# A change to a kernel

A Trainium2 kernel in raw Bass. Each change is traced through the code before it is run; then its result is given, and at the end why.

## The kernel

This version passes the check below. Parts that the changes do not touch are left out, as marked.

~~~python
from contextlib import ExitStack
import concourse.bass as bass
from concourse import mybir
F32 = mybir.dt.float32
F32R = mybir.dt.float32r
I32 = mybir.dt.int32
U32 = mybir.dt.uint32
ALU = mybir.AluOpType
ACT = mybir.ActivationFunctionType
AX = mybir.AxisListType
P = 128
B, NQ, D = 8, 512, 256
# ... lines 13 to 15 left out
KT = NK // P
# ... lines 17 to 19 left out
NP = H0 // 2
# ... lines 21 to 27 left out
QD = 32
# ... lines 29 to 36 left out
class Pair:
    def __init__(self, b, p, half, parity):
        self.g = b * NP + p
        self.p = p
        self.set = parity
        self.loads = b * (NP // 2) + half + 1
def pair(b, p):
# ... lines 44 to 49 stand in the diff
    dve.wait_ge(s_ln, before + 4)
    nc.vector.memset(veps, 0.0).then_inc(s_ln, 1)
    for qt in range(QT):
        nc.vector.bn_aggr(mv[:, qt, :], stats[:, qt, :]).then_inc(s_ln, 1)
    dve.wait_ge(s_ln, before + 9)
    nc.vector.tensor_scalar(veps, mv[:, :, 1], EPS, None, ALU.add).then_inc(s_ln, 1)
def scale_rows(nc, dve, xb, mv, rstd, xn, s_rstd, count, s_done):
    dve.wait_ge(s_rstd, count)
    for qt in range(QT):
        nc.vector.tensor_scalar(xn[:, qt, :], xb[qt], mv[:, qt, 0:1], rstd[:, qt:qt + 1],
                                ALU.subtract, ALU.mult).then_inc(s_done, 1)
def normalise_rows(nc, dve, xb, stats, mv, veps, rstd, xn, s_ln, s_rstd, b, count):
    row_statistics(nc, dve, xb, stats, mv, veps[:], s_ln, 14 * b)
    scale_rows(nc, dve, xb, mv, rstd, xn, s_rstd, count, s_ln)
def first_attention(nc, ident, ident_r, ones, mhalf, d, wk_parts, ctx_parts, x_next):
    with ExitStack() as ctx:
# ... lines 66 to 82 left out
        stats = sb("stats", [P, QT, 6])
        mv = sb("mv", [P, QT, 2])
        veps = sb("veps", [P, QT])
        rstd = sb("rstd", [P, QT])
        xn = sb("xn", [P, QT, D])
# ... lines 88 to 113 left out
        s_wh = sem("weights_high")
# ... lines 115 to 118 left out
        s_cs = sem("ctx_parts_stored")
        s_xin = sem("x_in")
# ... lines 121 to 126 left out
        s_ln = sem("ln_steps")
        s_rstd = sem("rstd")
        s_bias = sem("bias_added")
        s_tr = sem("transposed")
        s_xnT = sem("xnT_ready")
        s_vps = sem("v_projected")
        s_va = sem("v_kept_by_act")
        s_vd = sem("v_kept_by_dve")
        s_kq = sem("kq_projected")
        s_hi = sem("kq_split_hi")
        s_lo = sem("kq_split_lo")
# ... lines 138 to 168 left out
        def _(sp):
# ... lines 170 to 173 left out
            def load_w(pr, col):
                u = pr.set
                sp.dma_start(wq[:, u], d["wq"][bass.ds(col, 1)].rearrange("a (c k) n -> k (a c) n", k=P)
                             ).then_inc(s_w[u], 16)
                sp.dma_start(wk[:, u, :, :].bitcast(F32),
                             wk_parts[bass.ds(col, 1), :, :, :].rearrange("a p c n -> p (a c) n")
                             ).then_inc(s_w[u], 16)
# ... lines 181 to 183 left out
            def stack(nx, loading=None):
                u = nx.set
                heads = (slice(0, HD0), slice(HD0, P))
                def move(dst, src):
# ... lines 188 to 193 stand in the diff
                for hd in range(2):
                    move(q_hl[heads[0], u, hd, :], qz[heads[hd], hd, :])
                    move(q_hm[heads[0], u, hd, :], qz[heads[hd], hd, :])
                sp.wait_ge(s_lo, 3 * nx.g + 2)
                for hd in range(2):
                    move(q_hl[heads[1], u, hd, :], ql_n[heads[hd], :])
                sp.wait_ge(s_hi, 3 * nx.g + 3)
                for hd in range(2):
                    move(k_hh[heads[0], u, hd, :], kh_n[heads[hd], :])
                    move(k_hh[heads[1], u, hd, :], kh_n[heads[hd], :])
                sp.wait_ge(s_lo, 3 * nx.g + 3)
                for hd in range(2):
                    move(k_lm[heads[0], u, hd, :], kl_n[heads[hd], :])
            def load_context(b):
                sp.dma_start(ctx_raw[:, 0, :], d["ctxT"][bass.ds(b, 1), 0:P, :].rearrange("a k n -> k (a n)")
                             ).then_inc(s_ctx, 16)
                sp.dma_start(ctx_raw[0:DC1, 1, :],
                             d["ctxT"][bass.ds(b, 1), P:DC, :].rearrange("a k n -> k (a n)")
                             ).then_inc(s_ctx, 16)
# ... lines 213 to 215 left out
            def batch(b, first, last):
                if not last:
                    sp.wait_ge(s_cl, 2 * (b + 1))
                    sp.dma_start(x_in[:], x_view[:, bass.ds((b + 1) * QT, QT), :]).then_inc(s_xin, 16)
                sp.wait_ge(s_cl, 2 * (b + 1))
                for c, part in enumerate((ctx_high, ctx_low, ctx_tail)):
                    sp.dma_start(ctx_parts[bass.ds(b, 1), :, c, :].rearrange("a p k -> p (a k)"),
                                 part[:].bitcast(F32)).then_inc(s_cs, 16)
                sp.wait_ge(s_va, KT // 2 * (b + 1))
# ... lines 225 to 248 stand in the diff
            sp.dma_start(raw_k[:, 0, :].rearrange("p (a n) -> p a n", a=NP),
                         d["wk"][:, 0:P, :].rearrange("a k n -> k a n")).then_inc(s_raw, 16)
            sp.dma_start(raw_k[0:DC1, 1, :].rearrange("p (a n) -> p a n", a=NP),
# ... lines 252 to 254 left out
            sp.wait_ge(s_wh, 6)
# ... lines 256 to 259 left out
                             pieces_k[:, c, :].bitcast(F32).rearrange("p (a n) -> p a n", a=NP)
                             ).then_inc(s_ws, 16)
            sp.wait_ge(s_ws, 64)
# ... lines 263 to 270 stand in the diff
            batch(B - 1, False, True)
            store(B - 1)
            sp.wait_ge(s_xs, 16 * B)
            sp.wait_ge(s_cs, 48 * B)
        @block.tensor
        def _(pe):
            def turn_queries(b):
                pe.wait_ge(s_ln, 14 * (b + 1))
                for c in range(DCH):
                    for qt in range(QT):
                        mm = pe.transpose(ps_m[:, c, qt * P:(qt + 1) * P], xn[:, qt, c * P:(c + 1) * P],
                                          ident[:])
                mm.then_inc(s_tr, 1)
            def project_k(pr):
                u = pr.set
                for n in range(2):
                    keys = slice(n * 512, (n + 1) * 512)
                    for context, piece, rows in ctx_weights:
                        mm = pe.matmul(ps_m[:, n, :], wk[0:rows, u, piece, :], context[:, keys],
                                       start=(piece == 0 and context is ctx_weights[0][0]), stop=(piece == 3))
                    mm.then_inc(s_kq, 1)
            def project_q(pr):
# ... lines 293 to 297 left out
                pe.matmul(ps_x[:], wq[:, u, 1, :], xnT[:, 1, :], start=False, stop=True).then_inc(s_kq, 1)
            def max_scores(pr, c):
                hd, qt, n = c // (MS // 2), c // 2 % QT, c % 2
                if c == 0:
                    pe.wait_ge(s_lo, 3 * pr.g + 3)
                elif c >= 2:
# ... lines 304 to 306 left out
            def max_rows(pr):
# ... lines 308 to 310 left out
                if isinstance(pr.g, int) and pr.g == 0:
                    pe.wait_ge(s_lo, 2)
                elif not (isinstance(pr.g, int) and pr.g == 1):
# ... lines 314 to 318 left out
            def scores(pr, t, among=None):
# ... lines 320 to 328 left out
                if among is not None:
# ... lines 330 to 343 left out
            def denominators(pr, nx, nn):
                if nn is not None:
                    pe.wait_ge(s_lo, 3 * nn.g + 2)
                elif nx is not None:
# ... lines 348 to 355 left out
            def attend(pr, nx, nn, turned=None):
                todo = [(nx, c) for c in range(MS)] if nx is not None else []
                def maxima(count):
                    for _ in range(min(count, len(todo))):
                        max_scores(*todo.pop(0))
# ... lines 361 to 372 stand in the diff
                pe.wait_ge(s_vp[pr.set], 16 * pr.loads)
                pe.wait_ge(s_oraw, pr.g)
                probs_v(pr, 0)
                probs_v(pr, 1)
                maxima(2)
                for t in (3, 4, 5):
                    scores(pr, t, among())
                    maxima(1)
                probs_v(pr, 2)
                probs_v(pr, 3)
                maxima(2)
                scores(pr, 6, among())
                maxima(1)
                assert not todo
# ... lines 387 to 395 stand in the diff
                    project_k(nn)
                probs_v(pr, KT - 2)
                probs_v(pr, KT - 1)
                denominators(pr, nx, nn)
            def project_v(b, t):
                if t >= 2:
                    pe.wait_ge(s_va if t % 2 == 0 else s_vd, KT // 2 * b + t // 2)
                for n in range(2):
                    cols = slice(n * 512, (n + 1) * 512)
                    for context, piece, rows in ctx_weights:
                        mm = pe.matmul(ps_t[t % 2][:, n, :], context[:, t * P:(t + 1) * P], wv[0:rows, piece, cols],
                                       start=(piece == 0 and context is ctx_weights[0][0]), stop=(piece == 3))
                mm.then_inc(s_vps, 1)
            def project_out(b):
                pe.wait_ge(s_ot, NP * (b + 1))
                for qt in range(QT):
                    for hp in range(NP):
                        mm = pe.matmul(out_banks[qt][:, 0:D], oT[:, hp, qt * P:(qt + 1) * P],
                                       wout[:, hp, :], start=(hp == 0), stop=(hp == NP - 1))
# ... lines 415 to 427 stand in the diff
                else:
                    attend(pair(b, NP - 2), pair(b, NP - 1), pair(b + 1, 0), turned=b + 1)
                    attend(pair(b, NP - 1), pair(b + 1, 0), pair(b + 1, 1))
                    for t in range(KT):
# ... lines 432 to 448 stand in the diff
                    max_scores(first, c)
            max_rows(first)
            project_q(pair(0, 1))
# ... lines 452 to 457 stand in the diff
        @block.scalar
        def _(act):
            def exps(pr, t):
# ... lines 461 to 465 left out
            def split_high_k(nx):
                act.wait_ge(s_kq, 3 * nx.g + 3)
                nc.scalar.copy(kh_n[:], ps_m[:].rearrange("p a n -> p (a n)")).then_inc(s_hi, 1)
            def split_high_q(nx):
                act.wait_ge(s_kq, 3 * nx.g + 1)
                if not (isinstance(nx.g, int) and nx.g == 0):
                    act.wait_ge(s_stk, STACKS * nx.g)
                for hd in range(2):
                    rows = slice(hd * HD0, (hd + 1) * HD0)
                    nc.scalar.copy(qz[rows, hd, :], ps_x[rows, :]).then_inc(s_hi, 1)
# ... lines 476 to 483 left out
            def split_context_high(b, c):
                act.wait_ge(s_ctx, 32 * (b + 1))
                if c == 0:
                    out, whole = ctx_high[:], ctx_raw[:, 0, :]
                else:
                    out, whole = ctx_tail[0:DC1, :], ctx_raw[0:DC1, 1, :]
                nc.scalar.copy(out, whole).then_inc(s_ch, 1)
# ... lines 491 to 506 stand in the diff
                keep_o(pr)
            def keep_turned(b):
                act.wait_ge(s_tr, b + 1)
                nc.scalar.copy(xnT[:], ps_m[:]).then_inc(s_xnT, 1)
            def keep_v(b, t):
# ... lines 512 to 522 stand in the diff
                else:
                    attend(pair(b, NP - 2), pair(b, NP - 1), pair(b + 1, 0), turned=b + 1)
                    attend(pair(b, NP - 1), pair(b + 1, 0), pair(b + 1, 1))
                    act.wait_ge(s_vp[0], 16 * (NP // 2) * (b + 1))
# ... lines 527 to 537 left out
            for c in range(2):
                split_context_high(0, c)
            act.wait_ge(s_raw, 64)
            for whole, high, second, _low in split_tasks():
                nc.scalar.copy(high, whole).then_inc(s_wh, 1)
                if second is not None:
                    nc.scalar.copy(second, whole).then_inc(s_wh, 1)
            keep_turned(0)
# ... lines 546 to 557 left out
            with act.Fori(0, B - 1) as b:
# ... lines 559 to 561 left out
        def _(dve):
            rows = [x_in[:, qt, :] for qt in range(QT)]
            first_rows = [x_res[:, qt, :] for qt in range(QT)]
            def split_context_low(b, c):
                dve.wait_ge(s_ch, 2 * b + c + 1)
                if c == 0:
                    low, whole, high = ctx_low[:], ctx_raw[:, 0, :], ctx_high[:]
                else:
                    low, whole, high = ctx_tail[DC1:P, :], ctx_raw[0:DC1, 1, :], ctx_tail[0:DC1, :]
                nc.vector.tensor_tensor(low, whole, high, ALU.subtract).then_inc(s_cl, 1)
            def split_low(nx):
                for hd in range(2):
                    dve.wait_ge(s_hi, 3 * nx.g + 1 + hd)
                    rows = slice(hd * HD0, (hd + 1) * HD0)
                    nc.vector.tensor_tensor(ql_n[rows, :], ps_x[rows, :], qz[rows, hd, :],
                                            ALU.subtract).then_inc(s_lo, 1)
                dve.wait_ge(s_hi, 3 * nx.g + 3)
                nc.vector.tensor_tensor(kl_n[:], ps_m[:].rearrange("p a n -> p (a n)"), kh_n[:],
                                        ALU.subtract).then_inc(s_lo, 1)
# ... lines 581 to 588 left out
                nc.vector.tensor_reduce(mcol[:, :, HD0:HD0 + 2], mhalves[:], AX.X, ALU.max).then_inc(s_mcol, 1)
            def invert(pr, qt):
                if qt == 0:
                    dve.wait_ge(s_den, pr.g + 3)
# ... lines 593 to 601 stand in the diff
                if nx is not None:
# ... lines 603 to 617 stand in the diff
                dve.wait_ge(s_vps, KT * b + t + 1)
# ... lines 619 to 632 stand in the diff
                else:
                    attend(pair(b, NP - 3), pair(b, NP - 1), pair(b + 1, 0), split=b + 1)
                    attend(pair(b, NP - 2), pair(b + 1, 0), pair(b + 1, 1))
                    dve.wait_ge(s_vp[0], 16 * (NP // 2) * (b + 1))
# ... lines 637 to 640 left out
                if not last:
# ... lines 642 to 649 left out
            normalise_rows(nc, dve, first_rows, stats, mv, veps, rstd, xn, s_ln, s_rstd, 0, 1)
            for c in range(2):
                split_context_low(0, c)
            for n, (whole, high, _second, low) in enumerate(split_tasks()):
                dve.wait_ge(s_wh, n // 2 * 3 + n % 2 + 1)
# ... lines 655 to 665 left out
            with dve.Fori(0, B - 1) as b:
# ... lines 667 to 669 left out
        def _(pool):
# ... lines 671 to 674 left out
            def rstd_of(b):
                pool.wait_ge(s_ln, 14 * b + 10)
                nc.gpsimd.tensor_tensor(rstd[:], veps[:], mhalf[:, 0:QT], ALU.pow).then_inc(s_rstd, 1)
# ... lines 678 to 680 left out
                                        ALU.add).then_inc(s_bias, 1)
            def normalise(pr):
                pool.wait_ge(s_rec, QT * (pr.g + 1))
                pool.wait_ge(s_oraw, pr.g + 1)
# ... lines 685 to 695 stand in the diff
                    else:
                        pool.wait_ge(s_acc, (KT - 1) * (g + 1) + t - 1)
# ... lines 698 to 704 stand in the diff
                        normalise(pair_in_loop(b, h, u - 1))
                add_probs(b * NP + NP - 1)
                normalise(pair(b, NP - 2))
                normalise(pair(b, NP - 1))
# ... lines 709 to 711 left out
            rstd_of(0)
            pool.wait_ge(s_const, 32)
            with pool.Fori(0, B - 1) as b:
                batch(b, False)
            batch(B - 1, True)
def experts(nc, x_sb, ident, mhalf, d, x_before):
    with ExitStack() as ctx:
# ... lines 719 to 737 left out
        stats = sb("stats", [P, QT, 6])
        mv = sb("mv", [P, QT, 2])
        veps = sb("veps", [P, QT])
        rstd = sb("rstd", [P, QT])
        xn = sb("xn", [P, QT, D])
# ... lines 743 to 760 left out
        s_ln = sem("ln_steps")
        s_rstd = sem("rstd")
        s_tr = sem("transposed")
        s_xnT = sem("xnT_ready")
# ... lines 765 to 772 left out
        def _(sp):
# ... lines 774 to 784 left out
            with sp.Fori(0, B // 2) as i:
# ... lines 786 to 800 left out
        def _(pe):
# ... lines 802 to 810 left out
            def turn_rows(b):
                pe.wait_ge(s_ln, 14 * (b + 1))
                pe.wait_ge(s_xnT, b)
                for c in range(DCH):
                    for qt in range(QT):
                        mm = pe.transpose(ps_tr[:, c, qt * P:(qt + 1) * P], xn[:, qt, c * P:(c + 1) * P], ident[:])
                mm.then_inc(s_tr, 1)
            def two_batches(i, last):
                for u in range(2):
                    b = 2 * i + u
                    pe.wait_ge(s_xnT, b + 1)
# ... lines 822 to 831 left out
                    if not (last and u):
# ... lines 833 to 843 left out
            with pe.Fori(0, B // 2 - 1) as i:
# ... lines 845 to 847 left out
        def _(act):
            def keep_turned(b):
                act.wait_ge(s_tr, b + 1)
                nc.scalar.copy(xnT[:, :, bass.ds(b * NQ, NQ)], ps_tr[:]).then_inc(s_xnT, 1)
            def two_batches(i, last):
                for u in range(2):
# ... lines 854 to 861 left out
                    if not (last and u):
                        keep_turned(b + 1)
            keep_turned(0)
            with act.Fori(0, B // 2 - 1) as i:
# ... lines 866 to 868 left out
        def _(dve):
# ... lines 870 to 887 left out
            def normalise_batch(b):
                xb = [x_sb[:, bass.ds(b * QT + qt, 1), :].rearrange("p a f -> p (a f)") for qt in range(QT)]
                dve.wait_ge(s_tr, b)
                normalise_rows(nc, dve, xb, stats, mv, veps, rstd, xn, s_ln, s_rstd, b, b + 1)
# ... lines 892 to 902 left out
            with dve.Fori(0, B - 1) as b:
# ... lines 904 to 907 left out
        def _(pool):
            pool.wait_ge(s_rt, 3)
            nc.gpsimd.tensor_tensor(rs8[:], ve8[:], mhalf[0:B, 0:1], ALU.pow).then_inc(s_rp, 1)
            def rstd_of(b):
                pool.wait_ge(s_ln, 14 * b + 10)
                nc.gpsimd.tensor_tensor(rstd[:], veps[:], mhalf[:, 0:QT], ALU.pow).then_inc(s_rstd, 1)
            def two_batches(i, last):
                for u in range(2):
                    b = 2 * i + u
                    if not (last and u):
                        rstd_of(b + 1)
                    pool.wait_ge(s_w[u], 128 * (i + 1))
                    pool.wait_ge(s_ln, 14 * (b + 1))
# ... lines 921 to 929 left out
            rstd_of(0)
            with pool.Fori(0, B // 2 - 1) as i:
                two_batches(i, False)
            two_batches(B // 2 - 1, True)
def second_attention(nc, x_sb, ident, ident_r, mhalf, d, ctx_parts, x_dram, spare, s_win, s_xs):
    with ExitStack() as ctx:
# ... lines 936 to 954 left out
        stats = sb("stats", [P, QT, 6])
        mv = sb("mv", [P, QT, 2])
        veps = sb("veps", [P, QT])
        rstd = sb("rstd", [P, QT])
        xn = spare[:, 0:QT, :]
# ... lines 960 to 982 left out
        s_wh = sem("weights_high")
        s_wl = sem("weights_low")
        s_ctx = sem("ctx_loaded")
        s_ln = sem("ln_steps")
        s_rstd = sem("rstd")
        s_bias = sem("bias_added")
        s_tr = sem("transposed")
        s_xnT = sem("xnT_ready")
        s_vps = sem("v_projected")
        s_vk = sem("v_kept")
        s_kq = sem("vq_projected")
        s_hi = sem("vq_split_hi")
        s_lo = sem("vq_split_lo")
# ... lines 996 to 1031 left out
        def _(sp):
# ... lines 1033 to 1040 left out
            def spread(G, u):
                sp.wait_ge(s_hi, 3 * G + 3)
                for h in range(GH):
                    rows = slice(QD * h, QD * (h + 1))
                    sp.dma_start(qz[rows, u, h, :].bitcast(F32), qh[rows, u, :].bitcast(F32)).then_inc(s_qz, 16)
            def stack(G, n, u, first=False):
                if first:
                    sp.wait_ge(s_lo, 3 * G + 3)
                else:
                    sp.wait_ge(s_mkept, 2 * G)
                for h in range(GH):
                    rows = slice(QD * h, QD * (h + 1))
                    for dst, src in ((0, vh), (1, vh), (2, vl)):
                        sp.dma_start(vs[QD * dst:QD * (dst + 1), u, h, :].bitcast(F32),
                                     src[rows, u, :].bitcast(F32)).then_inc(s_st[u], 16)
                    for dst, src in ((0, qh), (1, ql), (2, qh)):
                        sp.dma_start(qs[QD * dst:QD * (dst + 1), u, h, :].bitcast(F32),
                                     src[rows, u, :].bitcast(F32)).then_inc(s_st[u], 16)
            def load_context(b):
                for c, part in enumerate((ctx_high, ctx_low, ctx_tail)):
                    sp.dma_start(part[:].bitcast(F32),
                                 ctx_parts[bass.ds(b, 1), :, c, :].rearrange("a p k -> p (a k)")
                                 ).then_inc(s_ctx, 16)
            def batch(b, left):
                G = NG * b
                spread(G + 2, 0)
                stack(G + 2, 2, 0)
                if left:
                    sp.wait_ge(s_kq, 3 * (G + 3) + 2)
                    load_context(b + 1)
                spread(G + 3, 1)
                stack(G + 3, 3, 1)
                if left:
                    spread(G + 4, 0)
                    stack(G + 4, 0, 0)
                    spread(G + 5, 1)
                    stack(G + 5, 1, 1)
                else:
                    sp.wait_ge(s_kq, 3 * NG * B)
# ... lines 1080 to 1083 left out
            load_context(0)
            sp.wait_ge(s_fill, FILLS)
            spread(0, 0)
            stack(0, 0, 0, first=True)
            spread(1, 1)
            stack(1, 1, 1, first=True)
            with sp.Fori(0, B - 2) as b:
# ... lines 1091 to 1094 left out
        def _(pe):
            def turn_queries(b, c):
                pe.wait_ge(s_ln, 14 * (b + 1))
                for qt in range(QT):
                    mm = pe.transpose(ps_x[:, qt * P:(qt + 1) * P], xn[:, qt, c * P:(c + 1) * P], ident[:])
                mm.then_inc(s_tr, 1)
            def project(G, n, c, between=None):
                if c > 0:
                    pe.wait_ge(s_lo, 3 * G + c)
                if c < 2:
                    keys = slice(c * 512, (c + 1) * 512)
                    for step, (context, piece, rows) in enumerate(ctx_weights):
                        mm = pe.matmul(ps_x[:], wvp[0:rows, piece, n, :], context[:, keys],
# ... lines 1108 to 1110 left out
                    mm.then_inc(s_kq, 1)
                else:
# ... lines 1113 to 1115 left out
                    pe.matmul(ps_x[:], wqp[:, 1, n, :], xnT[:, 1, :], start=False, stop=True).then_inc(s_kq, 1)
# ... lines 1117 to 1147 left out
            def attend(b, n, left):
                G, u = NG * b + n, n % 2
                todo = list(range(CMB)) if n < NG - 1 or left else []
                def maxima(count):
                    for _ in range(min(count, len(todo))):
                        max_scores(G + 1, (n + 1) % 2, todo.pop(0))
                ahead = n < NG - 2 or left
                maxima(2)
                pe.wait_ge(s_st[u], STACK * (2 * b + n // 2 + 1))
                for t in range(KT):
                    odd = t in (1, 3, 5)
                    if odd:
                        maxima(1)
                    scores(G, u, t, 0)
                    maxima(1)
                    scores(G, u, t, 1)
                    if t < KT - 1:
                        maxima(1)
                    if t == 1:
                        pe.wait_ge(s_oraw, G)
                    if t >= 1:
                        probs_v(G, n, t - 1)
                        if t < KT - 1:
                            maxima(1)
                    if ahead and n == 2 and t in (0, 2):
                        if t == 2:
                            pe.wait_ge(s_lo, 3 * (G + 2) + 1)
                        turn_queries(b + 1, t // 2)
                    if odd:
                        if ahead:
                            if n == 2 and t < 5:
                                pe.wait_ge(s_xnT, DCH * (b + 1) + t // 2 + 1)
                                pe.wait_ge(s_ctx, 48 * (b + 2))
                            project(G + 2, (n + 2) % NG, t // 2, maxima)
                        else:
                            maxima(1)
                        maxima(1)
                assert not todo
                if n < NG - 1 or left:
                    if ahead:
                        pe.wait_ge(s_lo, 3 * (G + 3))
                    max_rows(G + 1, (n + 1) % 2)
                probs_v(G, n, KT - 1)
            def project_v(b, t):
# ... lines 1192 to 1194 left out
                for step, (context, piece, rows) in enumerate(ctx_weights):
                    mm = pe.matmul(o, context[:, t * P:(t + 1) * P], wv[0:rows, piece, :],
# ... lines 1197 to 1204 left out
            def batch(b, left):
                pe.wait_ge(s_vk, KT * (b + 1))
                for n in range(NG):
                    attend(b, n, left)
# ... lines 1209 to 1224 left out
            for c in range(DCH):
                if c:
                    pe.wait_ge(s_xnT, c)
                turn_queries(0, c)
            pe.wait_ge(s_xnT, DCH)
# ... lines 1230 to 1235 left out
            for t in range(KT):
# ... lines 1237 to 1239 left out
                if t in (1, 3, 5):
                    pe.wait_ge(s_lo, 3 + t // 2)
                    project(1, 1, t // 2)
            pe.wait_ge(s_lo, 6)
# ... lines 1244 to 1246 left out
            with pe.Fori(0, B - 2) as b:
# ... lines 1248 to 1251 left out
        def _(act):
# ... lines 1253 to 1257 left out
            def split_high(G, n, c):
                u = n % 2
                act.wait_ge(s_kq, 3 * G + c + 1)
# ... lines 1261 to 1263 left out
            def keep_turned(b, c):
                act.wait_ge(s_tr, DCH * b + c + 1)
                nc.scalar.copy(xnT[:, c, :].rearrange("p (j r) -> p r j", j=JQ),
                               ps_x[:].rearrange("p (r j) -> p r j", j=JQ)).then_inc(s_xnT, 1)
# ... lines 1268 to 1273 left out
            def attend(b, n, left):
                G, u = NG * b + n, n % 2
                ahead = n < NG - 2 or left
                if ahead:
                    act.wait_ge(s_st[u], STACK * (2 * b + n // 2 + 1))
                for t in range(KT):
                    exps(G, t, 0)
                    exps(G, t, 1)
                    if ahead and n == 2 and t in (0, 2):
                        keep_turned(b + 1, t // 2)
                    if ahead and t in (1, 3, 5):
                        split_high(G + 2, (n + 2) % NG, t // 2)
                if n < NG - 1 or left:
                    keep_max_rows(G + 1, (n + 1) % 2)
            def batch(b, left):
                for n in range(NG):
                    attend(b, n, left)
# ... lines 1291 to 1293 left out
            for whole, high, second, _low in split_tasks():
                nc.scalar.copy(high, whole).then_inc(s_wh, 1)
                if second is not None:
                    nc.scalar.copy(second, whole).then_inc(s_wh, 1)
            for c in range(DCH):
                keep_turned(0, c)
# ... lines 1300 to 1310 left out
            with act.Fori(0, B - 2) as b:
# ... lines 1312 to 1315 left out
        def _(dve):
            def rows_of(b):
                return [x_sb[:, bass.ds(b * QT + qt, 1), :].rearrange("p a f -> p (a f)") for qt in range(QT)]
            def split_low(G, n, c):
# ... lines 1320 to 1323 left out
                nc.vector.scalar_tensor_tensor(low, ps_x[:], (bvp if c < 2 else bqp)[:, n:n + 1], high,
                                               ALU.add, ALU.subtract).then_inc(s_lo, 1)
# ... lines 1326 to 1346 left out
            def attend(b, n, left):
                G, u = NG * b + n, n % 2
                ahead = n < NG - 2 or left
                if n < NG - 1 or left:
                    for c in range(CMB):
                        if c == 2 and n > 0:
                            keep_o(G - 1)
                        if c == 5 and n > 0:
                            divide(G - 1, n - 1)
                        if ahead and c in LOWS:
                            if c == LOWS[0]:
                                dve.wait_ge(s_st[u], STACK * (2 * b + n // 2 + 1))
                            split_low(G + 2, (n + 2) % NG, LOWS.index(c))
                        take_max(G + 1, (n + 1) % 2, c)
                    combine(G + 1, (n + 1) % 2)
                elif n > 0:
                    keep_o(G - 1)
                    divide(G - 1, n - 1)
# ... lines 1365 to 1369 left out
            def normalise_batch(b):
                normalise_rows(nc, dve, rows_of(b), stats, mv, veps, rstd, xn, s_ln, s_rstd, b, b + 1)
            def batch(b, left):
                for n in range(NG):
                    attend(b, n, left)
                keep_o(NG * b + NG - 1)
                divide(NG * b + NG - 1, NG - 1)
                if left:
                    for t in range(KT):
                        keep_v(b + 1, t)
                        if left == 2 and t == 3:
                            dve.wait_ge(s_tr, DCH * (b + 2))
# ... lines 1382 to 1389 left out
            for n, (whole, high, _second, low) in enumerate(split_tasks()):
                dve.wait_ge(s_wh, n // 2 * 3 + n % 2 + 1)
# ... lines 1392 to 1402 left out
            dve.wait_ge(s_tr, DCH)
            normalise_batch(1)
            with dve.Fori(0, B - 2) as b:
# ... lines 1406 to 1409 left out
        def _(pool):
# ... lines 1411 to 1421 left out
            with pool.Fori(0, B) as b:
                pool.wait_ge(s_ln, 14 * b + 10)
                nc.gpsimd.tensor_tensor(rstd[:], veps[:], mhalf[:, 0:QT], ALU.pow).then_inc(s_rstd, 1)
                pool.wait_ge(s_ln, 14 * b + 14)
# ... lines 1426 to 1428 left out
def round_clipped(nc, dve, out, in_, scale, least, most, sem, before):
    nc.vector.tensor_scalar(out, in_, scale, least, ALU.mult, ALU.max).then_inc(sem, 1)
    dve.wait_ge(sem, before + 1)
    nc.vector.tensor_scalar(out, out, most, MAGIC, ALU.min, ALU.add).then_inc(sem, 1)
    dve.wait_ge(sem, before + 2)
    nc.vector.tensor_scalar(out, out, MAGIC, None, ALU.subtract).then_inc(sem, 1)
def quantised_layer(nc, ident, ones, mhalf, d, x_dram, out, spare, s_win, s_xs):
    x_view = x_dram.rearrange("(t p) f -> p t f", p=P)
    out_view = out.rearrange("(t p) f -> p t f", p=P)
    with ExitStack() as ctx:
        def sb(name, shape, dt=F32, to=ctx):
            return to.enter_context(nc.sbuf_tensor("f_" + name, shape, dt))
# ... lines 1441 to 1461 left out
        def psum(name, shape, to=ctx):
            return to.enter_context(nc.psum_tensor("f_" + name, shape, F32))
# ... lines 1464 to 1481 left out
        def whole_amax(block, key, cols, steps, turned):
            part, row, low, every, scale, inv = amax[key]
            @block.tensor
            def _(pe):
                pe.wait_ge(steps, 1)
                pe.transpose(ps_a[0:1, 0:P], part[:], ident[:]).then_inc(turned, 1)
                pe.wait_ge(steps, 3)
                pe.matmul(ps_a[:, P:P + 1], ones[0:1, :], low[:], start=True, stop=True).then_inc(turned, 1)
            @block.vector
            def _(dve):
                nc.vector.tensor_reduce(part[:], cols[:], AX.X, ALU.max).then_inc(steps, 1)
                dve.wait_ge(turned, 1)
# ... lines 1494 to 1496 left out
                dve.wait_ge(turned, 2)
# ... lines 1498 to 1507 left out
        with ExitStack() as ab:
            win = sb("win", [P, DCH, FF], F32R, to=ab)
            xnT = sb("xnT", [P, DCH, B * NQ], to=ab)
            with ExitStack() as a:
                xt = hid[:, 0:2, :].rearrange("p a (t f) -> p (a t) f", f=D)
                xn = sb("xn", [P, 2, QT, D], to=a)
                stats = sb("stats", [P, 2, QT, 6], to=a)
                mv = sb("mv", [P, 2, QT, 2], to=a)
                veps = sb("veps", [P, 2, QT], to=a)
                rstd = sb("rstd", [P, 2, QT], to=a)
# ... lines 1518 to 1524 left out
                s_ln = sem("ln_steps")
                s_rstd = sem("rstd")
                s_xn = sem("xn_ready")
                s_xm = sem("x_max")
                s_tr = sem("transposed")
                s_xnT = sem("xnT_ready")
                with nc.Block() as block:
# ... lines 1532 to 1546 left out
                    def _(pe):
# ... lines 1548 to 1555 left out
                        with pe.Fori(0, B // 2) as i:
                            for u in range(2):
                                b = 2 * i + u
                                pe.wait_ge(s_xn, QT * (b + 1))
                                pe.wait_ge(s_xnT, b)
                                for c in range(DCH):
                                    for qt in range(QT):
                                        mm = pe.transpose(ps_tr[:, c, qt * P:(qt + 1) * P],
                                                          xn[:, u, qt, c * P:(c + 1) * P], ident[:])
                                mm.then_inc(s_tr, 1)
                    @block.scalar
                    def _(act):
# ... lines 1568 to 1570 left out
                        with act.Fori(0, B) as b:
                            act.wait_ge(s_tr, b + 1)
                            nc.scalar.copy(xnT[:, :, bass.ds(b * NQ, NQ)], ps_tr[:]).then_inc(s_xnT, 1)
                    @block.vector
                    def _(dve):
# ... lines 1576 to 1578 left out
                        def statistics(b, u):
                            row_statistics(nc, dve, rows_of(b), stats[:, u], mv[:, u], veps[:, u, :], s_ln, 10 * b)
                        def normalise(b, u):
                            if not (isinstance(b, int) and b < 2):
                                dve.wait_ge(s_tr, b - 1)
                            scale_rows(nc, dve, rows_of(b), mv[:, u], rstd[:, u, :], xn[:, u], s_rstd, b + 1, s_xn)
                            dve.wait_ge(s_xn, QT * (b + 1))
                            nc.vector.tensor_reduce(x_max[:, bass.ds(b, 1)], xn[:, u], AX.XY, ALU.max,
# ... lines 1587 to 1594 left out
                        with dve.Fori(0, B // 2 - 1) as i:
# ... lines 1596 to 1601 left out
                    def _(pool):
                        with pool.Fori(0, B // 2) as i:
                            for u in range(2):
                                b = 2 * i + u
                                pool.wait_ge(s_ln, 10 * b + 10)
                                nc.gpsimd.tensor_tensor(rstd[:, u, :], veps[:, u, :], mhalf[:, 0:QT], ALU.pow
                                                        ).then_inc(s_rstd, 1)
# ... lines 1609 to 1622 left out
            with nc.Block() as block:
                @block.vector
                def _(dve):
# ... lines 1626 to 1648 left out
                    with dve.Fori(0, B // 2 - 1) as i:
# ... lines 1650 to 1837 left out
def build(nc, d, out):
    with ExitStack() as ctx:
        def sb(name, shape, to=ctx, dt=F32):
            return to.enter_context(nc.sbuf_tensor(name, shape, dt))
# ... lines 1842 to 1864 left out
def layouts(x, ctx_768, L0_xattn_w_q, L0_xattn_w_kv, L0_xattn_w_out, L0_xattn_b_out,
# ... lines 1866 to 1870 left out
    rows = lambda v: c(np.broadcast_to(v, (P, v.shape[-1])))
# ... lines 1872 to 1916 left out
~~~

## The check

Each version is built for the chip and then run in the instruction-level simulator with its race detector on. The run must end, and the outputs must be finite and agree with the reference within bounds. A version can fail by a data race, a semaphore race, a deadlock, NaN or inf, wrong values, a read of memory that it has not written, or a refusal by the build. The simulator fills memory that was never written with NaN and refuses most reads of bytes that still belong to an earlier tile.

## Change 1, to the kernel above

~~~diff
--- before.py
+++ after.py
@@ -44,6 +44,8 @@
     return Pair(b, p, p // 2, p % 2)
 def pair_in_loop(b, h, u):
     return Pair(b, 2 * h + 1 + u, h + (u + 1) // 2, (1 + u) % 2)
+def pair_in_six(b, h, u):
+    return Pair(b, 2 * h + u, h + u // 2, u % 2)
 def row_statistics(nc, dve, xb, stats, mv, veps, s_ln, before):
     for qt in range(QT):
         nc.vector.bn_stats(stats[:, qt, :], xb[qt]).then_inc(s_ln, 1)
@@ -188,6 +190,8 @@
                     sp.dma_start(dst.bitcast(F32), src.bitcast(F32)).then_inc(s_stk, 16)
                 if not (isinstance(nx.g, int) and nx.g < 2):
                     sp.wait_ge(s_qk, KT * nx.g - KT)
+                elif loading is not None:
+                    sp.wait_ge(s_kq, 3 * loading.g - 3)
                 if loading is not None:
                     load_w(loading, loading.p)
                 sp.wait_ge(s_hi, 3 * nx.g + 2)
@@ -225,24 +229,24 @@
                 sp.wait_ge(s_vd, KT // 2 * (b + 1))
                 sp.dma_start(v_pair[:, 0], v_all[:, :, 0:P]).then_inc(s_vp[0], 16)
                 load_values(pair(b, 1))
+                stack(pair(b, 1), pair(b, 2))
                 if not first:
                     store(b - 1)
                     sp.wait_ge(s_xs, 16 * b)
                 sp.dma_start(x_res[:], x_view[:, bass.ds(b * QT, QT), :]).then_inc(s_xres, 16)
-                if not last:
-                    sp.wait_ge(s_ln, 14 * (b + 2))
-                    load_context(b + 1)
                 with sp.Fori(0, NP // 2 - 2) as h:
                     for v in range(2):
                         stack(pair_in_loop(b, h, v + 1), pair_in_loop(b, h, v + 2))
                         load_values(pair_in_loop(b, h, v + 1))
                 stack(pair(b, NP - 2), pair(b, NP - 1))
                 load_values(pair(b, NP - 2))
+                if not last:
+                    sp.wait_ge(s_ln, 14 * (b + 2))
+                    load_context(b + 1)
                 stack(pair(b, NP - 1), None if last else pair(b + 1, 0))
                 load_values(pair(b, NP - 1))
                 if not last:
                     stack(pair(b + 1, 0), pair(b + 1, 1))
-                    stack(pair(b + 1, 1), pair(b + 1, 2))
             load_context(0)
             sp.dma_start(raw_v[:, 0, :], d["wv"][0:P, :]).then_inc(s_raw, 16)
             sp.dma_start(raw_v[0:DC1, 1, :], d["wv"][P:DC, :]).then_inc(s_raw, 16)
@@ -263,8 +267,6 @@
             load_w(pair(0, 0), 0)
             load_w(pair(0, 1), 1)
             stack(pair(0, 0))
-            load_w(pair(0, 2), 2)
-            stack(pair(0, 1))
             batch(0, True, False)
             with sp.Fori(1, B - 1) as b:
                 batch(b, False, False)
@@ -361,12 +363,7 @@
                 def among():
                     return todo.pop(0) if todo else None
                 scores(pr, 0)
-                if turned is not None:
-                    pe.wait_ge(s_lo, 3 * nx.g + 3)
-                    turn_queries(turned)
                 scores(pr, 1)
-                if turned is not None:
-                    pe.wait_ge(s_xnT, turned + 1)
                 maxima(2)
                 scores(pr, 2, among())
                 maxima(1)
@@ -387,9 +384,13 @@
                 scores(pr, 7)
                 if nx is not None:
                     max_rows(nx)
+                if turned is not None:
+                    turn_queries(turned)
                 probs_v(pr, 4)
                 probs_v(pr, 5)
                 if nn is not None:
+                    if turned is not None:
+                        pe.wait_ge(s_xnT, turned + 1)
                     project_q(nn)
                     if turned is not None:
                         pe.wait_ge(s_cl, 2 * (turned + 1))
@@ -415,13 +416,9 @@
                     mm.then_inc(s_out, 1)
                 pe.wait_ge(s_x, QT * (b + 1))
             def batch(b, last):
-                pe.wait_ge(s_va, KT // 2 * (b + 1))
-                pe.wait_ge(s_vd, KT // 2 * (b + 1))
-                attend(pair(b, 0), pair(b, 1), pair(b, 2))
-                with pe.Fori(0, NP // 2 - 2) as h:
+                with pe.Fori(0, NP // 2 - 1) as h:
                     for u in range(2):
-                        attend(pair_in_loop(b, h, u), pair_in_loop(b, h, u + 1), pair_in_loop(b, h, u + 2))
-                attend(pair(b, NP - 3), pair(b, NP - 2), pair(b, NP - 1))
+                        attend(pair_in_six(b, h, u), pair_in_six(b, h, u + 1), pair_in_six(b, h, u + 2))
                 if last:
                     attend(pair(b, NP - 2), pair(b, NP - 1), None)
                     attend(pair(b, NP - 1), None, None)
@@ -432,17 +429,21 @@
                         project_v(b + 1, t)
                     pe.wait_ge(s_lo, 3 * NP * (b + 1) + 6)
                 project_out(b)
+                if not last:
+                    pe.wait_ge(s_va, KT // 2 * (b + 2))
+                    pe.wait_ge(s_vd, KT // 2 * (b + 2))
             pe.sem_inc(s_pv, KT)
             pe.sem_inc(s_den, 2)
             pe.wait_ge(s_id, 1)
             turn_queries(0)
-            pe.wait_ge(s_xnT, 1)
             pe.wait_ge(s_cl, 2)
+            pe.wait_ge(s_wh, 3)
             pe.wait_ge(s_wl, 2)
             first = pair(0, 0)
             for t in range(KT):
                 project_v(0, t)
                 if t == KT // 2 - 1:
+                    pe.wait_ge(s_xnT, 1)
                     project_q(first)
                     project_k(first)
                 for c in FIRST_MAXIMA.get(t, []):
@@ -452,6 +453,8 @@
             project_k(pair(0, 1))
             pe.wait_ge(s_const, 32)
             pe.wait_ge(s_sel, 4)
+            pe.wait_ge(s_va, KT // 2)
+            pe.wait_ge(s_vd, KT // 2)
             with pe.Fori(0, B - 1) as b:
                 batch(b, False)
             batch(B - 1, True)
@@ -491,16 +494,15 @@
             def attend(pr, nx, nn, turned=None):
                 for t in range(KT):
                     exps(pr, t)
-                    if turned is not None:
-                        if t == 0:
-                            keep_turned(turned)
-                        if t in (2, 4):
-                            if t == 2:
-                                act.wait_ge(s_kq, 3 * NP * turned)
-                                act.wait_ge(s_cs, 48 * turned)
-                            split_context_high(turned, t // 4)
+                    if turned is not None and t in (4, 6):
+                        if t == 4:
+                            act.wait_ge(s_kq, 3 * NP * turned)
+                            act.wait_ge(s_cs, 48 * turned)
+                        split_context_high(turned, t // 6)
                 if nx is not None:
                     keep_max_rows(nx)
+                if turned is not None:
+                    keep_turned(turned)
                 if nn is not None:
                     split_high_q(nn)
                     split_high_k(nn)
@@ -512,11 +514,9 @@
                 act.wait_ge(s_vps, KT * b + t + 1)
                 nc.scalar.copy(v_all[:, t, :], ps_t[0][:].rearrange("p a n -> p (a n)")).then_inc(s_va, 1)
             def batch(b, last):
-                attend(pair(b, 0), pair(b, 1), pair(b, 2))
-                with act.Fori(0, NP // 2 - 2) as h:
+                with act.Fori(0, NP // 2 - 1) as h:
                     for u in range(2):
-                        attend(pair_in_loop(b, h, u), pair_in_loop(b, h, u + 1), pair_in_loop(b, h, u + 2))
-                attend(pair(b, NP - 3), pair(b, NP - 2), pair(b, NP - 1))
+                        attend(pair_in_six(b, h, u), pair_in_six(b, h, u + 1), pair_in_six(b, h, u + 2))
                 if last:
                     attend(pair(b, NP - 2), pair(b, NP - 1), None)
                     attend(pair(b, NP - 1), None, None)
@@ -593,9 +593,7 @@
                     dve.wait_ge(s_ot, pr.g)
                 cols = slice(qt * P, (qt + 1) * P)
                 nc.vector.reciprocal(recip[:, cols], ps_x[:, cols]).then_inc(s_rec, 1)
-            def attend(before, nx, nn, split=None, normalised=None):
-                if normalised is not None:
-                    row_statistics(nc, dve, rows, stats, mv, veps[:], s_ln, 14 * normalised)
+            def attend(before, nx, nn, split=None, measured=None, scaled=None):
                 if before is not None:
                     invert(before, 0)
                     invert(before, 1)
@@ -603,15 +601,19 @@
                     for c in range(MS):
                         if before is not None and c in (4, 12):
                             invert(before, 2 if c == 4 else 3)
-                        if split is not None and c in (6, 12):
-                            split_context_low(split, c // 12)
                         take_max(nx, c)
                     join_max(nx)
                 elif before is not None:
                     invert(before, 2)
                     invert(before, 3)
-                if normalised is not None:
-                    scale_rows(nc, dve, rows, mv, rstd, xn, s_rstd, normalised + 1, s_ln)
+                if split is not None:
+                    split_context_low(split, 0)
+                    split_context_low(split, 1)
+                if measured is not None:
+                    dve.wait_ge(s_xin, 16 * measured)
+                    row_statistics(nc, dve, rows, stats, mv, veps[:], s_ln, 14 * measured)
+                if scaled is not None:
+                    scale_rows(nc, dve, rows, mv, rstd, xn, s_rstd, scaled + 1, s_ln)
                 if nn is not None:
                     split_low(nn)
             def keep_v(b, t):
@@ -619,14 +621,11 @@
                 nc.vector.tensor_copy(v_all[:, t, :], ps_t[1][:].rearrange("p a n -> p (a n)")
                                       ).then_inc(s_vd, 1)
             def batch(b, last):
-                if not last:
-                    dve.wait_ge(s_tr, b + 1)
-                    dve.wait_ge(s_xin, 16 * (b + 1))
-                attend(None, pair(b, 1), pair(b, 2), normalised=None if last else b + 1)
+                attend(None, pair(b, 1), pair(b, 2), measured=None if last else b + 1)
                 with dve.Fori(0, NP // 2 - 2) as h:
                     for u in range(2):
                         attend(pair_in_loop(b, h, u - 1), pair_in_loop(b, h, u + 1), pair_in_loop(b, h, u + 2))
-                attend(pair(b, NP - 4), pair(b, NP - 2), pair(b, NP - 1))
+                attend(pair(b, NP - 4), pair(b, NP - 2), pair(b, NP - 1), scaled=None if last else b + 1)
                 if last:
                     attend(pair(b, NP - 3), pair(b, NP - 1), None)
                     attend(pair(b, NP - 2), None, None)
@@ -685,11 +684,9 @@
                 nc.gpsimd.tensor_tensor(oT[:, pr.p, :] if isinstance(pr.p, int) else
                                         oT[:, bass.ds(pr.p, 1), :].rearrange("p a n -> p (a n)"),
                                         o_raw[:], recip[:], ALU.mult).then_inc(s_ot, 1)
-            def add_probs(g, normalised=None):
+            def add_probs(g):
                 acc = prob_sum[:]
                 for t in range(1, KT):
-                    if t == 3 and normalised is not None:
-                        rstd_of(normalised)
                     pool.wait_ge(s_exp, KT * g + t + 1)
                     if t == 1:
                         pool.wait_ge(s_den, g + 2)
@@ -698,7 +695,9 @@
                     nc.gpsimd.tensor_tensor(acc, prob[:, (t - 1) % RING] if t == 1 else acc,
                                             prob[:, t % RING], ALU.add).then_inc(s_acc, 1)
             def batch(b, last):
-                add_probs(b * NP, None if last else b + 1)
+                add_probs(b * NP)
+                if not last:
+                    rstd_of(b + 1)
                 with pool.Fori(0, NP // 2 - 1) as h:
                     for u in range(2):
                         add_probs(b * NP + 2 * h + 1 + u)
~~~

### Trace

1. Hunks in order.
 - `pair_in_six`: new indices p, set, loads.
 - `stack`: a new `s_kq` wait when `nx.g < 2` and something is loaded.
 - SP `batch`: `stack(pair(b, 1), pair(b, 2))` moves from the end of batch b-1 into batch b. The `s_ln` wait and `load_context(b + 1)` (`ctx_raw`) move late.
 - SP preamble: `load_w(pair(0, 2), 2)` and `stack(pair(0, 1))` removed.
 - PE `attend`: `turn_queries` (`ps_m`, `xn`) moves after `max_rows`; the `s_xnT` wait moves before `project_q(nn)`.
 - PE `batch`: six pairs in a loop; the `s_va`/`s_vd` waits move to the end of the batch and into the preamble. The preamble gains `s_wh` 3 and delays `s_xnT` 1.
 - ACT: context splits at t = 4, 6; `keep_turned` after `keep_max_rows`; six-pair loop.
 - DVE: statistics, scaling and context lows placed separately; the `s_tr` wait dropped.
 - Pool: `rstd_of(b + 1)` after the first `add_probs`.

2. Indices. The value of NP is not printed, but wv has 1024 columns used as pairs of P, so NP = 8. `Fori(0, NP // 2 - 1)` gives h = 0, 1, 2 and pairs 0 to 5. Trip h=0: u=0 gives (0,1,2), u=1 gives (1,2,3). Trip h=2, u=1: (5,6,7). `pair_in_six(b, h, 3)` has p = 2h+3, half = h+1, parity 1, and `loads` = 4b+h+2, equal to `pair(b, 2h+3)`. The list then continues with 6 and 7. DVE covers nx = 1, then 2 to 5 (h = 0, 1), then 6, 7 and the next pair 0. The lists agree.

3. Integer tests on `g`. PE runs batches 0 to B-2 under `pe.Fori`, so `pr.g` there is an expression before and after. On SP, `batch(0, True, False)` has an integer b. `pair(0, 1).g` = 1 takes the new `elif` and waits `s_kq` >= 3*2-3 = 3. `project_q` gives one increment and `project_k` two, so both readers of weight set 0 have finished before `load_w(pair(0, 2))` overwrites it. PE reaches 3 in the preamble at t = KT//2-1 with no need of that load. This also keeps the second load of `s_w[0]` behind the waits on the first.

4. Does the later stack of pair 1 starve anyone? For batch b > 0, SP waits `s_va`, `s_vd`, loads values, then enters `stack(pair(b, 1), pair(b, 2))`. Its wait is `s_qk` >= KT*8b, reached in attend(7) of batch b-1. Its `s_hi` and `s_lo` counts come from splits whose ACT side waits `s_stk` >= STACKS*(8b+1); that needs only the stack of pair 0, issued at the end of SP batch b-1. PE's `s_lo` wait of 3*NP*(b+1)+6 needs splits, not stack 1. Overwriting `qz` and `kh_n` for pair 2 waits `s_stk` of two stacks, so stack 1 has read them. In batch 0, `s_va` and `s_vd` come from preamble projections, and the pair 1 split needs only stack 0. Closed.

5. Does that stack's weight load hit a live set? Pair(b,0) is projected in attend(6) of the previous batch. `s_qk` = KT*8b includes scores of attend(7), later on PE, whose matmuls complete in program order according to the Trainium skill's TensorE page. Safe. `store(b - 1)` behind the stack waits for nothing that the stack blocks.

6. DVE `s_ln` counts. The preamble leaves 14. In batch 0, `measured=1` uses before = 14: waits at 18 and 23, ending at 24. Pool waits 14*1+10 = 24, and `scaled=1` adds four for 28. SP waits 14*(0+2) = 28 and `turn_queries(1)` waits 28. The middle batch b=3: before = 56, Pool 66, end 70. The last, b=6: before = 98, Pool 108, end 112. Only DVE increments `s_ln`. `rstd` for b+1 is written after 14(b+1) was passed, so the earlier scaling has read it; `veps` is rewritten after DVE waited `s_rstd` b+1.

7. Can Pool's wait block DVE's measuring? DVE measures after `join_max(pair 1)`, which needs PE's maxima within attend(0). Those interleave with scores and exps of pair 0, whose `add_probs(b * NP)` finishes before `rstd_of`. Exps of pair 1 may stall on Pool, but PE attend(0) does not need them. `s_xin` >= 16(b+1) comes from the first DMA of SP's batch, gated by `s_cl` 2(b+1), met in the previous batch. Pool is released.

8. Is `xn` overwritten while transposed, now that `dve.wait_ge(s_tr, b + 1)` is gone? Transposes for batch b are in attend(6) of batch b-1, or the preamble. DVE scales b+1 after taking maxima produced by PE in attend(5) of batch b. Earlier, `split_low` waits `s_hi`, incremented by ACT after `keep_turned(b)` waited `s_tr`. The strict FIFO that the Trainium skill's PSUM page gives for ScalarE queues supports that chain. Ordered.

9. `x_in` now lives longer, to the scaling in attend(5). Its reload needs `s_cl` 2(b+2), whose subtractions are issued after that scaling, in the next DVE attend; DVE is strict FIFO, and `split_low(pair 7)` and the `s_ch` wait stand between. `mv` keeps its values meanwhile: no other writer is printed in this section.

10. `load_context(b + 1)` waits 14(b+2), produced before `split_low(pair 7)` and needing pair 6's maxima. Stack 6 and its values are already issued. The context splits' old reads of `ctx_raw` ended by `s_cl` 2(b+1). ACT in attend(6) at t = 4 waits `s_kq` = 24(b+1), met by `project_k(pair 7)` in attend(5), and `s_cs`, from the batch's first stores. Neither depends on stack 7, which follows the load.

11. `ps_m` in attend(6). Was pair 7's k projection read before `turn_queries` overwrites it? `max_scores` at c = 0 waits `s_lo` 3*g+3 with pr = nx, earlier in the same attend. If the maxima themselves lie in `ps_m`, as that wait suggests, their readers are `take_max`, followed by `join_max`; `max_rows` consumes `mcol`. Its waits are partly in the omitted lines 308 to 310 and 314 to 318, so that part cannot be quoted. `project_k(nn)`, which overwrites `ps_m` from the same point onward in every attend, needs the identical release. `project_k` here comes after `s_xnT`, so `keep_turned` has read `ps_m`.

12. ACT order is `keep_max_rows`, `keep_turned`, `split_high_q`; PE order is `max_rows`, `turn_queries`, probs, wait `s_xnT`, `project_q`. No cross wait. The old `xnT` is last read by `project_q(pair 7)` in attend(5), before the transposes. ACT's copy follows `s_tr`. Good.

13. Context lows: `split_context_low` follows `join_max(pair 7)`; ACT has issued highs at t = 4 and 6 of that attend. PE waits `s_cl` only before `project_k(nn)`, after all maxima and `max_rows`. DVE then splits pair (b+1, 0), which needs that `project_k`. No cycle.

14. The preamble. `project_v(0, 0)` reads `wv` pieces; formerly `s_xnT` 1 covered all ACT copies. Task n waits `n // 2 * 3 + n % 2 + 1`: 1, 2, 4, 5, so the first two tasks take three `s_wh` counts. The added `s_wh` 3 with `s_wl` 2 covers them. `ps_m` is free for `project_k(first)` after the moved `s_xnT` wait. V copies can now begin before ACT's last weight copy; whether `v_all` shares bytes with staging tensors stands in omitted lines.

15. V waits at batch boundaries: batch b ends with KT/2*(b+2), the same number that batch b+1 began with. The preamble supplies KT/2, so scores never overwrite unread `ps_t` banks. `project_out(b)` keeps its place before that wait.

16. Weighing. No count disagrees and no wait cycle appears. The riskiest new access is the transposition into `ps_m` amid the attend, closed on the k side by `pe.wait_ge(s_lo, 3 * pr.g + 3)` and followed by `pe.wait_ge(s_xnT, turned + 1)`. The remaining doubt is the hidden waits of `max_rows` and preamble aliasing, where a data race would show first. The forecast is a pass.

Verdict before the run: it passes the check (chance of passing: 83 in 100).

### Result

The version passed the check. It also gave the right result on a Trainium2 chip.

## Why change 1 passed

A near version failed with a data race:

~~~text
RaceCondition: Single-core race (core 0)
READ(a0_wv) without proper synchronization with prior op WRITE(a0_wv) which is Activation instruction #10, but this READ is only synchronized with Activation instructions through #9.
Prior Instruction I-2620 : ACT TensorCopy out=[dt.float32r@a0_wv_set+264192:[[4096, 64], [1, 1024]]] in=[dt.float32@a0_oT_set+1024:[[4096, 64], [1, 1024]]]  update:S[a0_weights_high]++1
Current Instruction I-825 :  PE Matmult out=[dt.float32@a0_t0_set:[[1024, 128], [1, 512]]] in=[dt.float32r@a0_wv_set+2048:[[4096, 128], [1, 512]], dt.float32r@a0_ctx_tail_set:[[1024, 128], [1, 128]]] start_tensor_calc=False stop_tensor_calc=False tile_size=(128, 128) tile_position=(0, 0) 
~~~

From that version to this one:

~~~diff
--- before.py
+++ after.py
@@ -438,4 +438,5 @@
             turn_queries(0)
             pe.wait_ge(s_cl, 2)
+            pe.wait_ge(s_wh, 3)
             pe.wait_ge(s_wl, 2)
             first = pair(0, 0)
~~~

The easiest place to break is the first `project_v(0, 0)` on PE. It reads every piece of `wv`, which ACT and DVE fill through `split_tasks()`. Before the change `pe.wait_ge(s_xnT, 1)` stood ahead of it. `keep_turned(0)` follows all the weight copies on ACT's strict FIFO queue, so that wait covered them all. The change moves it to t == KT // 2 - 1, after the first projections have started.

What remains is `pe.wait_ge(s_wl, 2)`. DVE's wait `n // 2 * 3 + n % 2 + 1` gives 1 and 2 for the first two tasks, so two lows prove only `s_wh` 2. The second task's extra copy, `nc.scalar.copy(second, whole).then_inc(s_wh, 1)`, is count 3.

In the near version nothing on PE waited for it before `project_v(0, 0)`. The message names an ACT write at `a0_wv` offset 264192 = 64 * 4096 + 2048, partitions 64 to 127 from column 2048. The PE read starts at column 2048 over 128 partitions, with `ctx_tail` as the other operand. PE was synchronised through ACT #9 and the write is #10. The added `pe.wait_ge(s_wh, 3)` closes exactly that copy. The rule comes from the message: each read needs proper synchronization, here a wait, that covers the last write of its bytes.

The trace in hindsight. The forecast was right. Step 14 decided it: it recounted the task waits as 1, 2, 4, 5, gave three `s_wh` counts to the first two tasks, and named the removed cover of `s_xnT` 1. It did not say that `s_wl` 2 alone reaches only `s_wh` 2. Steps 11 and 14 left doubts on omitted lines: the wait inside `max_rows`, and whether `v_all` shares bytes with staging. The simulator pass shows no race there in this build. The correct chip output is one separate observation. Step 2 inferred NP = 8 from the 1024 columns of `wv`.

To carry over. When a wait on a late step of an in-order engine is moved past a consumer, list every earlier write to the bytes the consumer reads that it covered by implication, and check that the remaining waits reach the last of them, including an extra copy that the second engine's count skips.
